# A change to a kernel

A Trainium2 kernel in Tile for eight cores. Each change is traced through the code before it is run; then its result is given, and at the end why.

## The inputs

From the reference program:

~~~python
kernel_name = 'mk_decoder_preln_d1_seqx_r4_e54141'
~~~

The reference program's inputs, by name, type and shape, before any split over the cores:

~~~text
x: bfloat16 [2, 512, 1024]
ctx_4096: bfloat16 [2, 1024, 1024]
L0_attn_Wq: bfloat16 [1024, 1024]
L0_attn_Wk: bfloat16 [1024, 256]
L0_attn_Wv: bfloat16 [1024, 256]
L0_attn_Wo: bfloat16 [1024, 1024]
L0_xattn_x1_scale: bfloat16 [1]
L0_xattn_x1_zp: bfloat16 [1]
L0_xattn_x2_scale: bfloat16 [1]
L0_xattn_x2_zp: bfloat16 [1]
L0_ffn_weight: bfloat16 [1024, 1024]
L0_ffn_bias: bfloat16 [1024]
~~~

## The kernel

This version passes the check below.

~~~python
import ml_dtypes
import numpy as np
import concourse.bass as bass
import concourse.tile as tile
from concourse import mybir
from concourse.libnrt import (
    PhysicalAddress,
    get_dma_mask_from_physical,
    logical_to_physical_core_id,
)
F32 = mybir.dt.float32
BF16 = mybir.dt.bfloat16
FP16 = mybir.dt.float16
I32 = mybir.dt.int32
I16 = mybir.dt.int16
U8 = mybir.dt.uint8
ALU = mybir.AluOpType
ACTF = mybir.ActivationFunctionType
AX = mybir.AxisListType
ENG = mybir.EngineType
T = 512
D = 1024
NT = 4
KT = 8
HD = 32
P = 128
EPS = 1e-5
CHUNKS = (256, 256, 256, 256)
PIECES = ((0, 0, 512), (1, 0, 256), (1, 256, 256))
SM_SCALE = 1.0 / float(np.sqrt(np.float32(HD)))
NORM2 = 72.0 * float(np.sqrt(HD))
def input_shard_spec():
    return {
        "x": ("core_a", None, None),
        "ctx_4096": ("core_a", ("core_b", "hbm"), None),
        "L0_attn_Wq": (None, ("core_b", "hbm")),
        "L0_attn_Wk": (None, ("core_b", "hbm")),
        "L0_attn_Wv": (None, ("core_b", "hbm")),
        "L0_ffn_weight": (("core_a", "core_b", "hbm"), None),
    }
def _rope_tables():
    inv = 1.0 / 500000.0 ** (np.arange(0, HD, 2, dtype=np.float32) / np.float32(HD))
    f = np.einsum("i,j->ij", np.arange(T, dtype=np.float32), inv.astype(np.float32))
    cos, sin = np.cos(f), np.sin(f)
    tab = np.concatenate([cos, cos, -sin, sin], axis=1).astype(np.float16)
    return np.ascontiguousarray(tab.reshape(NT, P, 2 * HD).transpose(1, 0, 2))
class _Peer:
    def __init__(self, arm):
        self.rank = arm.logical % 8
        self.base = arm.logical - self.rank
        self.node = arm.node_id_4
        self.phys = arm.pa.phys
    def to(self, r):
        ph = logical_to_physical_core_id(self.base + r, self.node, trn_type="TRN2")
        pa = PhysicalAddress.from_phys(ph)
        return pa.rid, pa.pnc, get_dma_mask_from_physical(self.phys, ph)
def _take(mask, taken, n):
    out = 0
    for e in range(16):
        if n and (mask & ~taken) >> e & 1:
            out |= 1 << e
            n -= 1
    assert n == 0
    return out
def kernel(tc: tile.TileContext, ins: dict, outs: list) -> None:
    nc = tc.nc
    x_d, c_d = ins["x"][0], ins["ctx_4096"][0]
    wq_d, wk_d, wv_d, wo_d = (ins["L0_attn_W" + s] for s in "qkvo")
    wf_d, bias_d = ins["L0_ffn_weight"], ins["L0_ffn_bias"]
    out_d = outs[0][:, :, :].rearrange("b t d -> (b t) d")
    rope_d = nc.inline_tensor(_rope_tables(), name="rope_tab")
    identh_d = nc.inline_tensor(np.eye(P, dtype=np.float16), name="identh_tab")
    identb_d = nc.inline_tensor(np.eye(P, dtype=np.float32).astype(ml_dtypes.bfloat16), name="identb_tab")
    with (
        tc.tile_pool(name="per", bufs=1) as per,
        tc.tile_pool(name="wk", bufs=2) as wk,
    ):
        x_sb = per.tile([P, NT, D], BF16, name="x_sb")
        wq = per.tile([P, KT, 256], BF16, name="wq")
        wkv = per.tile([P, 2, KT, 64], BF16, name="wkv")
        wo = per.tile([P, KT, D], BF16, name="wo")
        craw = per.tile([P, 2, D], BF16, name="craw")
        cu8 = per.tile([P, 2, D], U8, name="cu8")
        cq = per.tile([P, 4, 2, D], FP16, name="cq")
        cqu = per.tile([P, 4, 2, D], U8, name="cqu")
        nrm = per.tile([P, NT, 10], F32, name="nrm")
        wf = per.tile([P, D], BF16, name="wf")
        wfi = per.tile([P, D], I16, name="wfi")
        wfh = per.tile([P, D], FP16, name="wfh")
        wfT = per.tile([P, KT, P], FP16, name="wfT")
        wfA = per.tile([P, 8, KT, P], FP16, name="wfA")
        bias_b = per.tile([P, D], BF16, name="bias_b")
        bias_q = per.tile([P, D], I16, name="bias_q")
        xres = per.tile([P, D], BF16, name="xres")
        rope = per.tile([P, NT, 2 * HD], FP16, name="rope")
        ident_b = per.tile([P, P], BF16, name="ident_b")
        ident_h = per.tile([P, P], FP16, name="ident_h")
        sc4 = per.tile([P, 4], BF16, name="sc4")
        sc = per.tile([P, 8], F32, name="sc")
        ones_b = per.tile([P, P], BF16, name="ones_b")
        ncs = per.tile([P, 384], F32, name="ncs")
        eps_t = per.tile([P, 1], F32, name="eps_t")
        cst = per.tile([P, 2], F32, name="cst")
        vaug = per.tile([P, NT, 2, HD + 1], BF16, name="vaug")
        qkT = per.tile([P, 4, NT, P], BF16, name="qkT")
        ctxS = per.tile([P, NT, 2, P], BF16, name="ctxS")
        ctxR = per.tile([P, 4, 2, P], BF16, name="ctxR")
        x1 = per.tile([P, D], F32, name="x1")
        x2 = per.tile([P, D], F32, name="x2")
        xh = per.tile([P, D], FP16, name="xh")
        xc = per.tile([P, D], F32, name="xc")
        qT = per.tile([P, KT, P], FP16, name="qT")
        gath = [per.tile([P, 8, n], BF16, name=f"gath{i}") for i, n in enumerate(CHUNKS)]
        dum = per.tile([P, T], BF16, name="dum")
        def ld_x(t):
            nc.sync.dma_start(out=x_sb[:, t, :], in_=x_d[t * P : (t + 1) * P, :])
        ld_x(0)
        nc.sync.dma_start(out=wq[:], in_=wq_d[:, :].rearrange("(p k) n -> p k n", p=P))
        for i, w_d in enumerate((wk_d, wv_d)):
            nc.sync.dma_start(out=wkv[:, i, :, :], in_=w_d[:, :].rearrange("(p k) n -> p k n", p=P))
        ld_x(1)
        ld_x(2)
        ld_x(3)
        nc.scalar.dma_start(out=ident_b[:], in_=identb_d[:, :])
        nc.scalar.dma_start(out=ident_h[:], in_=identh_d[:, :])
        nc.scalar.dma_start(out=rope[:], in_=rope_d[:, :, :])
        for i, nm in enumerate(("x1_scale", "x1_zp", "x2_scale", "x2_zp")):
            nc.gpsimd.dma_start(
                out=sc4[:, i : i + 1], in_=ins["L0_xattn_" + nm][:].partition_broadcast(P)
            )
        nc.sync.dma_start(out=craw[:], in_=c_d.rearrange("(k p) n -> p k n", p=P))
        nc.sync.dma_start(out=wf[:], in_=wf_d[:, :])
        pid = nc.sync.partition_id()
        nc.sync.dma_start(out=xres[:], in_=x_d[bass.ds((pid & 3) * P, P), :])
        nc.sync.dma_start(out=wo[:], in_=wo_d[:, :].rearrange("(k p) n -> p k n", p=P))
        nc.sync.dma_start(out=bias_b[:], in_=bias_d[:].partition_broadcast(P))
        nc.scalar.preload_act_table_set("natural_log_exp_and_others")
        nc.vector.memset(eps_t[:], EPS)
        nc.vector.memset(cst[:, 0:1], float(np.log(256.0)))
        nc.vector.memset(cst[:, 1:2], -127.5 / 256.0)
        nc.vector.memset(dum[:], 0.0)
        nc.vector.memset(ones_b[:], 1.0)
        nc.vector.memset(vaug[:], 1.0)
        def prep_scalars():
            nc.vector.reciprocal(sc[:, 7:8], sc4[:, 0:1])
            nc.vector.reciprocal(sc[:, 2:3], sc4[:, 2:3])
            nc.gpsimd.tensor_scalar(sc[:, 1:2], sc4[:, 1:2], 1024.0, None, ALU.add)
            nc.gpsimd.tensor_copy(sc[:, 3:4], sc4[:, 3:4])
            nc.gpsimd.tensor_tensor(sc[:, 4:5], sc4[:, 0:1], sc4[:, 2:3], ALU.mult)
            nc.gpsimd.tensor_scalar(sc[:, 5:6], sc[:, 1:2], -1.0, None, ALU.mult)
            nc.gpsimd.tensor_scalar(sc[:, 6:7], sc4[:, 3:4], -1.0, None, ALU.mult)
            nc.scalar.activation(sc[:, 0:1], sc[:, 7:8], ACTF.Ln)
        def ln_stats(srcs):
            st = wk.tile([P, len(srcs), 6], F32, name="bnst", bufs=4)
            for i, s in enumerate(srcs):
                nc.vector.bn_stats(st[:, i, :], s)
            mv = wk.tile([P, 2], F32, name="mv", bufs=4)
            nc.vector.bn_aggr(mv[:], st[:])
            rs = wk.tile([P, 1], F32, name="rs", bufs=4)
            nc.scalar.activation(rs[:], mv[:, 1:2], ACTF.Ln, bias=eps_t[:])
            nc.scalar.activation(rs[:], rs[:], ACTF.Exp, scale=-0.5)
            return mv, rs
        with tc.collective(
            replica_groups=[list(range(8))],
            shared_outs=[wfA[:], ctxR[:], cqu[:]] + [g[:] for g in gath],
            sems=11,
        ) as cc:
            s_wf, s_ctx = cc.sems[0], cc.sems[1]
            s_cq = cc.sems[2]
            s_out = cc.sems[3:11]
            def tile_attention(ps):
                sq = wk.tile([P, NT, 10, HD], BF16, name="sq", bufs=1)
                raw_t, cs_t, rp_t = {}, {}, {}
                r_t, tp_t, st_t, rs_t, xn_t, xT_t, mm_t, qk_t, s_t, pt_t, pv_t, cx_t = {}, {}, {}, {}, {}, {}, {}, {}, {}, {}, {}, {}
                def warm(n):
                    wt = ps.tile([P, 384], F32, name="mm", bufs=1)
                    for _ in range(n):
                        nc.tensor.matmul(
                            wt[:], lhsT=dum[:, 0:P], rhs=dum[:, 0:384], start=True, stop=True
                        )
                def stat_a(t):
                    st_t[t] = wk.tile([P, 2, 6], F32, name="bnst", bufs=4)
                    nc.vector.bn_stats(st_t[t][:, 0, :], x_sb[:, t, 0:512])
                def stat_b(t, now=True):
                    nc.vector.bn_stats(st_t[t][:, 1, :], x_sb[:, t, 512:1024])
                    mv = wk.tile([P, 2], F32, name="mv", bufs=4)
                    nc.vector.bn_aggr(mv[:], st_t[t][:])
                    rs = wk.tile([P, 1], F32, name="rs", bufs=4)
                    rs_t[t] = mv, rs
                    if now:
                        rstd_x(t)
                def rstd_x(t):
                    mv, rs = rs_t[t]
                    nc.scalar.activation(rs[:], mv[:, 1:2], ACTF.Ln, bias=eps_t[:])
                    nc.scalar.activation(rs[:], rs[:], ACTF.Exp, scale=-0.5)
                def norm(t):
                    mv, rs = rs_t[t]
                    xn_t[t] = wk.tile([P, D], BF16, name="xn", bufs=1)
                    nc.vector.tensor_scalar(
                        xn_t[t][:], x_sb[:, t, :], mv[:, 0:1], rs[:], ALU.subtract, ALU.mult
                    )
                def trans(t):
                    xv = (xn_t[t][:] if t in xn_t else x_sb[:, t, :]).rearrange("p (a k) -> p k a", k=KT)
                    xT_t[t] = wk.tile([P, KT, P], BF16, name="xT", bufs=3)
                    tp_t[t] = []
                    for k0, n in ((0, 4), (4, 4)) if t == 0 else ((0, 8),):
                        tp = ps.tile([P, n, P], BF16, name="tp", bufs=2)
                        for k in range(n):
                            nc.tensor.transpose(tp[:, k, :], xv[:, k0 + k, :], ident_b[:])
                        tp_t[t].append((tp, k0, n))
                def trans_ev(t, *engs):
                    for (tp, k0, n), eng in zip(tp_t[t], engs):
                        eng(xT_t[t][:, k0 : k0 + n, :], tp[:])
                def colsum(c0, c1):
                    if c0 == 0:
                        cs_t[0] = ps.tile([P, 2, T], F32, name="s", bufs=2)
                    for k in range(KT):
                        w = wq[:, k, :] if c0 == 0 else wkv[:, :, k, :]
                        nc.tensor.matmul(
                            cs_t[0][:, 0, c0:c1], lhsT=ones_b[:], rhs=w,
                            start=(k == 0), stop=(k == KT - 1),
                        )
                def colsum_ev():
                    nc.scalar.mul(ncs[:], cs_t[0][:, 0, 0:384], -1.0)
                def qkv_q(t, k0=0, k1=KT):
                    if k0 == 0:
                        mm_t[t] = ps.tile([P, 384], F32, name="pv" if t == 1 else "mm", bufs=1)
                    for k in range(k0, k1):
                        nc.tensor.matmul(
                            mm_t[t][:, 0:256], lhsT=xT_t[t][:, k, :], rhs=wq[:, k, :],
                            start=(k == 0), stop=(k == KT - 1),
                        )
                def qkv_kv(t):
                    for k in range(KT):
                        nc.tensor.matmul(
                            mm_t[t][:, 256:384], lhsT=xT_t[t][:, k, :], rhs=wkv[:, :, k, :],
                            start=(k == 0), stop=(k == KT - 1),
                        )
                def evac_n(t):
                    qk_t[t] = wk.tile([P, 384], BF16, name="qk")
                    nc.scalar.copy(qk_t[t][:], mm_t[t][:])
                    rp_t[t] = rope[:, t, :]
                    nc.gpsimd.tensor_copy(
                        vaug[:, t, :, 0:HD], qk_t[t][:, 320:384].rearrange("p (g d) -> p g d", g=2)
                    )
                def evac(t):
                    mv, rs = rs_t[t]
                    qk_t[t] = wk.tile([P, 384], BF16, name="qk")
                    nc.vector.scalar_tensor_tensor(
                        qk_t[t][:], ncs[:], mv[:, 0:1], mm_t[t][:], ALU.mult, ALU.add
                    )
                def scale_v(t):
                    nc.gpsimd.tensor_scalar(
                        vaug[:, t, :, 0:HD], qk_t[t][:, 320:384].rearrange("p (g d) -> p g d", g=2),
                        rs_t[t][1][:], None, ALU.mult,
                    )
                def scale_rope(t):
                    rp_t[t] = wk.tile([P, 2 * HD], BF16, name="rp")
                    nc.gpsimd.tensor_scalar(rp_t[t][:], rope[:, t, :], rs_t[t][1][:], None, ALU.mult)
                def norm_sq(t):
                    raw = qk_t[t][:]
                    nc.vector.tensor_tensor(sq[:, t, :, :], raw, raw, ALU.mult)
                def norm_sum(t):
                    nc.vector.tensor_reduce(nrm[:, t, :], sq[:, t, :, :], AX.X, ALU.add)
                def ropes(t):
                    qk = qk_t[t][:, 0:320].rearrange("p (a b c) -> p a b c", b=2, c=16)
                    cosb = rp_t[t][:, 0:HD].unsqueeze(1).to_broadcast([P, 10, HD])
                    r1 = wk.tile([P, 10, HD], BF16, name="r1")
                    r2 = wk.tile([P, 10, 2, 16], BF16, name="r2")
                    nc.vector.tensor_tensor(
                        r1[:], qk.rearrange("p a b c -> p a (b c)"), cosb, ALU.mult
                    )
                    for hf in range(2):
                        sb = rp_t[t][:, HD + 16 * hf : HD + 16 * hf + 16]
                        sb = sb.unsqueeze(1).to_broadcast([P, 10, 16])
                        nc.vector.tensor_tensor(r2[:, :, hf, :], qk[:, :, 1 - hf, :], sb, ALU.mult)
                    qr = wk.tile([P, 10, HD], BF16, name="qr", bufs=4)
                    nc.vector.tensor_tensor(
                        qr[:], r1[:], r2[:].rearrange("p a b c -> p a (b c)"), ALU.add
                    )
                    qk_t[t] = qr
                def qtrans(t):
                    tq = ps.tile([P, 4, P], BF16, name="tp", bufs=2)
                    for i in range(4):
                        if i < 2:
                            nc.tensor.transpose(
                                tq[:, i, :],
                                qk_t[t][:, 4 * i : 4 * i + 4, :].rearrange("p h d -> p (h d)"), ident_b[:],
                            )
                        else:
                            for c in range(0, P, HD):
                                nc.tensor.transpose(
                                    tq[c : c + HD, i, :], qk_t[t][:, 6 + i, :], ident_b[:],
                                    tile_position=(0, c),
                                )
                    nc.vector.tensor_copy(qkT[:, :, t, :], tq[:])
                def scores(t, j, last=False):
                    g, hh = divmod(j, 2)
                    w = (t + 1) * P
                    s = ps.tile([P, 2, T], F32, name="s", bufs=2)
                    for i in range(t + 1):
                        for h2 in range(2):
                            r = 32 * (2 * hh + h2)
                            nc.tensor.matmul(
                                s[:, h2, i * P : (i + 1) * P],
                                lhsT=qkT[r : r + 32, 2 + g, i, :],
                                rhs=qkT[r : r + 32, g, t, :],
                                start=True, stop=True, tile_position=(r, 0),
                            )
                    pt = wk.tile([P, 2, T], BF16, name="pt", bufs=16)
                    if last:
                        nc.scalar.activation(pt[:, :, w - P : w], s[:, :, w - P : w], ACTF.Exp, scale=SM_SCALE)
                        nc.scalar.activation(pt[:, :, 0 : w - P], s[:, :, 0 : w - P], ACTF.Exp, scale=SM_SCALE)
                    else:
                        nc.scalar.activation(pt[:, :, 0:w], s[:, :, 0:w], ACTF.Exp, scale=SM_SCALE)
                    nc.gpsimd.affine_select(
                        pt[:, :, t * P : w], pt[:, :, t * P : w],
                        pattern=[[0, 2], [1, P]], compare_op=ALU.is_ge, fill=0.0,
                        base=0, channel_multiplier=-1,
                    )
                    pt_t[t, j] = pt
                def values(t, j):
                    g, hh = divmod(j, 2)
                    if j == 0:
                        bank = "mm" if t % 2 else "pv"
                        pv_t[t, 0] = pv_t[t, 1] = ps.tile([P, 8, HD + 1], F32, name=bank, bufs=1)
                    if (t, j) == (NT - 1, 2):
                        pv_t[t, 1] = ps.tile([P, 8, HD + 1], F32, name="pv", bufs=1)
                    for h2 in range(2):
                        for i in range(t + 1):
                            nc.tensor.matmul(
                                pv_t[t, g][:, 2 * j + h2, :],
                                lhsT=pt_t[t, j][:, h2, i * P : (i + 1) * P],
                                rhs=vaug[:, i, g, :],
                                start=(i == 0), stop=(i == t),
                            )
                def context(t, gs=(0, 2)):
                    g0, g1 = gs
                    pv = pv_t[t, g0][:, 4 * g0 : 4 * g1, :]
                    rl = wk.tile([P, 8], F32, name="rl", bufs=3)
                    rl = rl[:, 4 * g0 : 4 * g1]
                    nc.vector.reciprocal(rl.unsqueeze(2), pv[:, :, HD : HD + 1])
                    if t not in cx_t:
                        cx_t[t] = wk.tile([P, 2, P], BF16, name="cx")
                    nc.vector.tensor_tensor(
                        cx_t[t][:, g0:g1, :].rearrange("p g (h d) -> p (g h) d", d=HD),
                        pv[:, :, 0:HD], rl.unsqueeze(2).to_broadcast([P, 4 * (g1 - g0), HD]), ALU.mult,
                    )
                def context_t(t, gs=(0, 2)):
                    g0, g1 = gs
                    tcx = ps.tile([P, 2, P], BF16, name="tp", bufs=2)
                    for g in range(g0, g1):
                        nc.tensor.transpose(tcx[:, g, :], cx_t[t][:, g, :], ident_b[:])
                    nc.vector.tensor_copy(ctxS[:, t, g0:g1, :], tcx[:, g0:g1, :])
                def in_range():
                    g1 = wk.tile([P, NT * 10], BF16, name="g1")
                    nc.vector.tensor_scalar(
                        g1[:], nrm[:].rearrange("p t h -> p (t h)"), NORM2, None, ALU.is_le
                    )
                    cnt = ps.tile([1, NT * 10], F32, name="tp", bufs=2)
                    nc.tensor.matmul(cnt[:], lhsT=ones_b[:, 0:1], rhs=g1[:], start=True, stop=True)
                    return cnt
                def count(cnt):
                    ok = wk.tile([1, 1], I32, name="ok")
                    with nc.allow_low_precision("counts up to 5120"):
                        nc.vector.tensor_reduce(ok[:], cnt[:], AX.X, ALU.add)
                    return ok
                def exact_attention():
                    mask = per.tile([P, NT, T], BF16, name="mask")
                    nc.gpsimd.memset(mask[:], 0.0)
                    nc.gpsimd.affine_select(
                        mask[:], mask[:], pattern=[[P, NT], [-1, T]], compare_op=ALU.is_ge,
                        fill=-1e30, base=0, channel_multiplier=1,
                    )
                    qkf = qkT[:].rearrange("p g t q -> p (g t) q")
                    with tc.For_i(0, 2 * NT) as m:
                        g, t = (m >> 2) & 1, m & 3
                        q = wk.tile([P, 1, P], BF16, name="qx")
                        k = wk.tile([P, 1, NT, P], BF16, name="kx")
                        v = wk.tile([P, NT, 1, HD + 1], BF16, name="vx")
                        nc.vector.tensor_copy(q[:], qkf[:, bass.ds(m, 1), :])
                        nc.vector.tensor_copy(v[:], vaug[:, :, bass.ds(g, 1), :])
                        nc.vector.tensor_copy(k[:], qkT[:, bass.ds(((m >> 2) & 1) + 2, 1), :, :])
                        pv = ps.tile([P, 4, HD + 1], F32, name="pv", bufs=1)
                        for hh in range(2):
                            s = ps.tile([P, 2, T], F32, name="s", bufs=2)
                            for h2 in range(2):
                                r = 32 * (2 * hh + h2)
                                nc.tensor.matmul(
                                    s[:, h2, :], lhsT=q[r : r + 32, 0, :],
                                    rhs=k[r : r + 32, 0, :, :].rearrange("p t q -> p (t q)"),
                                    start=True, stop=True, tile_position=(r, 0),
                                )
                            sm = wk.tile([P, 2, T], F32, name="sm", bufs=1)
                            mk = mask[:, bass.ds(t, 1), :]
                            nm = wk.tile([P, 2], F32, name="nmax")
                            for h2 in range(2):
                                nc.vector.scalar_tensor_tensor(
                                    sm[:, h2, :], s[:, h2, :], SM_SCALE, mk[:, 0, :], ALU.mult, ALU.add
                                )
                            nc.vector.tensor_reduce(nm[:], sm[:], AX.X, ALU.max)
                            nc.vector.tensor_scalar(nm[:], nm[:], -1.0, None, ALU.mult)
                            pe = wk.tile([P, 2, T], BF16, name="pe", bufs=1)
                            tp = ps.tile([P, 2, NT, P], BF16, name="tp", bufs=2)
                            for h2 in range(2):
                                nc.scalar.activation(
                                    pe[:, h2, :], sm[:, h2, :], ACTF.Exp, bias=nm[:, h2 : h2 + 1]
                                )
                                for i in range(NT):
                                    nc.tensor.transpose(
                                        tp[:, h2, i, :], pe[:, h2, i * P : (i + 1) * P], ident_b[:]
                                    )
                            pT = wk.tile([P, 2, NT, P], BF16, name="pT", bufs=1)
                            nc.vector.tensor_copy(pT[:], tp[:])
                            for h2 in range(2):
                                for i in range(NT):
                                    nc.tensor.matmul(
                                        pv[:, 2 * hh + h2, :], lhsT=pT[:, h2, i, :],
                                        rhs=v[:, i, 0, :],
                                        start=(i == 0), stop=(i == NT - 1),
                                    )
                        rl = wk.tile([P, 4], F32, name="rlx")
                        nc.vector.reciprocal(rl[:].unsqueeze(2), pv[:, :, HD : HD + 1])
                        cx = wk.tile([P, 4, HD], BF16, name="cxx")
                        nc.vector.tensor_tensor(
                            cx[:], pv[:, :, 0:HD], rl[:].unsqueeze(2).to_broadcast([P, 4, HD]), ALU.mult
                        )
                        tcx = ps.tile([P, P], BF16, name="tp", bufs=2)
                        nc.tensor.transpose(tcx[:], cx[:].rearrange("p h d -> p (h d)"), ident_b[:])
                        nc.vector.tensor_copy(
                            ctxS[:, bass.ds(m & 3, 1), bass.ds(g, 1), :],
                            tcx[:].unsqueeze(1).unsqueeze(1),
                        )
                def ffn_bias():
                    nc.gpsimd.tensor_scalar(bias_q[:], bias_b[:], 256.0, 0.0, ALU.mult, ALU.add)
                def ffn_weight():
                    nc.vector.tensor_scalar(wfi[:], wf[:], 256.0, 0.0, ALU.mult, ALU.add)
                    nc.vector.tensor_copy(wfh[:], wfi[:])
                def ffn_weight_t():
                    tw = ps.tile([P, KT, P], FP16, name="tp", bufs=2)
                    for k in range(KT):
                        nc.tensor.transpose(tw[:, k, :], wfh[:, k * P : (k + 1) * P], ident_h[:])
                    return tw
                def ffn_weight_ev(tw):
                    nc.scalar.copy(wfT[:], tw[:])
                def ctx_quant(k):
                    nc.gpsimd.tensor_scalar(
                        cu8[:, k, :], craw[:, k, :], sc[:, 2:3], sc[:, 3:4], ALU.mult, ALU.add
                    )
                def ctx_conv(i, eng):
                    dst, src = cq[:, i // 2, i % 2, :], cqu[:, i // 2, i % 2, :]
                    if eng is nc.scalar:
                        eng.activation(dst, src, ACTF.Identity, bias=sc[:, 6:7])
                    else:
                        eng.tensor_scalar(dst, src, sc[:, 6:7], None, ALU.add)
                def ctx_send():
                    for arm in tc.SwitchCoreId([ENG.Pool], n=256):
                        me = _Peer(arm)
                        half = me.rank - me.rank % 4
                        taken, trs = 0, []
                        for j in range(4):
                            rid, pnc, mask = me.to(half + j)
                            m = _take(mask, taken, 4)
                            taken |= m
                            trs.append(
                                bass.RemoteDMATransfer(
                                    dma_engine_mask=m,
                                    srcs=[cu8[:].rearrange("p k n -> p (k n)")],
                                    dsts=[
                                        bass.Dst(
                                            cqu[:, me.rank % 4, :, :].rearrange("p k n -> p (k n)"),
                                            rid=rid, pnc=pnc, write_sem=s_cq.sem,
                                        )
                                    ],
                                )
                            )
                        cc.remote_dma_fused(trs)
                    cc.wait_inc(s_cq, 16, acquire=[cqu[:]])
                def sc2(t, j, last=False):
                    scores(t, j)
                    scores(t, j + 1, last)
                def val2(t, j):
                    values(t, j)
                    values(t, j + 1)
                act, dve = nc.scalar.copy, nc.vector.tensor_copy
                warm(10)
                stat_a(0)
                stat_b(0)
                norm(0)
                colsum(0, 256)
                trans(0)
                trans_ev(0, dve, act)
                colsum(256, 384)
                stat_a(1)
                stat_b(1, False)
                colsum_ev()
                trans(1)
                qkv_q(0)
                qkv_kv(0)
                trans_ev(1, act)
                rstd_x(1)
                scale_rope(1)
                stat_a(2)
                stat_b(2, False)
                trans(2)
                evac_n(0)
                qkv_q(1)
                trans_ev(2, act)
                ropes(0)
                stat_a(3)
                qkv_kv(1)
                qtrans(0)
                rstd_x(2)
                prep_scalars()
                scale_rope(2)
                ctx_quant(0)
                evac(1)
                qkv_q(2, 0, 4)
                sc2(0, 0)
                qkv_q(2, 4, 8)
                sc2(0, 2)
                scale_v(1)
                qkv_kv(2)
                trans(3)
                trans_ev(3, act)
                ropes(1)
                stat_b(3, False)
                evac(2)
                qtrans(1)
                qkv_q(3, 0, 4)
                sc2(1, 0)
                rstd_x(3)
                scale_rope(3)
                ctx_quant(1)
                ctx_send()
                scale_v(2)
                qkv_q(3, 4, 8)
                ropes(2)
                sc2(1, 2)
                qtrans(2)
                qkv_kv(3)
                norm_sq(0)
                norm_sum(0)
                evac(3)
                scale_v(3)
                sc2(2, 0)
                val2(0, 0)
                ropes(3)
                val2(0, 2)
                qtrans(3)
                sc2(2, 2)
                ffn_weight()
                context(0)
                val2(1, 0)
                sc2(3, 0)
                val2(1, 2)
                norm_sq(1)
                norm_sum(1)
                context(1)
                scores(3, 2)
                val2(2, 0)
                context_t(0)
                norm_sq(2)
                norm_sum(2)
                scores(3, 3, True)
                val2(2, 2)
                norm_sq(3)
                norm_sum(3)
                context(2)
                context_t(1)
                cnt = in_range()
                tw = ffn_weight_t()
                ok = count(cnt)
                values(3, 0)
                values(3, 1)
                context(3, (0, 1))
                values(3, 2)
                context_t(2)
                values(3, 3)
                context(3, (1, 2))
                context_t(3, (0, 1))
                context_t(3, (1, 2))
                ffn_weight_ev(tw)
                ok = nc.values_load(
                    ok[0:1, 0:1], engines=[ENG.PE, ENG.Activation, ENG.DVE, ENG.Pool, ENG.SP],
                    min_val=0, max_val=P * NT * 10,
                )
                with tc.If(ok < P * NT * 10):
                    exact_attention()
                ffn_bias()
                for i, eng in enumerate((act, dve, act, dve, act, dve, act, dve)):
                    ctx_conv(i, nc.scalar if eng is act else nc.vector)
                warm(4)
            with (
                tc.tile_pool(name="psA", bufs=1, space=bass.MemoryType.PSUM) as ps,
                tc.manual_schedule(engines={ENG.PE, ENG.Activation, ENG.DVE, ENG.Pool}),
            ):
                tile_attention(ps)
            for arm in tc.SwitchCoreId([ENG.Pool], n=256):
                me = _Peer(arm)
                half = me.rank - me.rank % 4
                taken, trs = 0, []
                for j in range(4):
                    rid, pnc, mask = me.to(half + j)
                    m = _take(mask, taken, 4)
                    taken |= m
                    trs.append(
                        bass.RemoteDMATransfer(
                            dma_engine_mask=m,
                            srcs=[ctxS[:, j, :, :].rearrange("p g q -> p (g q)")],
                            dsts=[
                                bass.Dst(
                                    ctxR[:, me.rank % 4, :, :].rearrange("p g q -> p (g q)"),
                                    rid=rid, pnc=pnc, write_sem=s_ctx.sem,
                                )
                            ],
                        )
                    )
                cc.remote_dma_fused(trs)
            cc.wait_inc(s_ctx, 16, acquire=[ctxR[:]])
            inc = cc.remote_dma_broadcast_einops(
                wfA[:].rearrange("p r k o -> p r (k o)"), wfT[:].rearrange("p k o -> p (k o)"),
                remote_sem=s_wf, repeat="R p f -> S p R f",
            )
            cc.wait_inc(s_wf, inc, acquire=[wfA[:]])
            def warm(n):
                for _ in range(n):
                    nc.tensor.matmul(wtile[:], lhsT=dum[:, 0:P], rhs=dum[:], start=True, stop=True)
            def pipeline(items, *stages):
                for i in range(max(n for n, _ in stages) + len(items)):
                    for n, stage in stages:
                        if 0 <= i - n < len(items):
                            stage(*items[i - n])
            def rstd(st, bias):
                mv = wk.tile([P, 2], F32, name="mv", bufs=4)
                nc.vector.bn_aggr(mv[:], st[:])
                rs = wk.tile([P, 1], F32, name="rs", bufs=4)
                nc.scalar.activation(rs[:], mv[:, 1:2], ACTF.Ln, bias=eps_t[:])
                nc.scalar.activation(rs[:], rs[:], ACTF.Exp, scale=-0.5, bias=bias)
                return mv, rs
            with (
                tc.tile_pool(name="psB", bufs=1, space=bass.MemoryType.PSUM, reuse_waits="tile") as ps,
                tc.manual_schedule(engines={ENG.PE, ENG.Activation, ENG.DVE}),
            ):
                wtile = ps.tile([P, T], F32, name="wt", bufs=1)
                a = [ps.tile([P, T], F32, name="acc", bufs=5) for _ in PIECES]
                st = wk.tile([P, len(PIECES), 6], F32, name="bnst2", bufs=2)
                for i, (n, c0, w) in enumerate(PIECES):
                    nc.tensor.matmul(
                        a[i][:, 0:w], lhsT=ident_b[:],
                        rhs=xres[:, n * T + c0 : n * T + c0 + w], start=True, stop=False,
                    )
                    for k in range(KT):
                        nc.tensor.matmul(
                            a[i][:, 0:w], lhsT=ctxR[:, k // 2, k % 2, :],
                            rhs=wo[:, k, n * T + c0 : n * T + c0 + w],
                            start=False, stop=(k == KT - 1),
                        )
                    nc.vector.bn_stats(st[:, i, :], a[i][:, 0:w])
                    if i < 2:
                        nc.scalar.copy(x1[:, n * T + c0 : n * T + c0 + w], a[i][:, 0:w])
                warm(6)
                mv, rs = rstd(st, sc[:, 0:1])
                nc.scalar.copy(x1[:, n * T + c0 : n * T + c0 + w], a[i][:, 0:w])
                b = [ps.tile([P, T], F32, name="acc", bufs=5) for _ in PIECES]
                tq2 = ps.tile([P, KT, P], FP16, name="tp", bufs=2)
                kk = ((0, 2), (2, 5), (5, 8))
                def center2(k0, k1):
                    cs = slice(k0 * P, k1 * P)
                    nc.vector.tensor_scalar(xc[:, cs], x1[:, cs], mv[:, 0:1], None, ALU.subtract)
                def quant2(k0, k1):
                    cs = slice(k0 * P, k1 * P)
                    nc.vector.tensor_scalar(xh[:, cs], xc[:, cs], rs[:], sc[:, 1:2], ALU.mult, ALU.add)
                def clip2(k0, k1):
                    cs = slice(k0 * P, k1 * P)
                    nc.vector.tensor_scalar(xh[:, cs], xh[:, cs], 1024.0, 1279.0, ALU.max, ALU.min)
                    for k in range(k0, k1):
                        nc.tensor.transpose(tq2[:, k, :], xh[:, k * P : (k + 1) * P], ident_h[:])
                    nc.scalar.activation(
                        qT[:, k0:k1, :], tq2[:, k0:k1, :], ACTF.Identity, bias=sc[:, 5:6]
                    )
                def mm2(k0, k1):
                    for k in range(k0, k1):
                        nc.tensor.matmul(
                            b[0][:], lhsT=qT[:, k, :], rhs=cq[:, k // 2, k % 2, 0:T],
                            start=(k == 0), stop=(k == KT - 1),
                        )
                pipeline(kk, (0, center2), (1, quant2), (1, clip2), (2, mm2))
                st = wk.tile([P, len(PIECES), 6], F32, name="bnst2", bufs=2)
                for i, (n, c0, w) in enumerate(PIECES):
                    cs = slice(n * T + c0, n * T + c0 + w)
                    for k in range(KT):
                        if i:
                            nc.tensor.matmul(
                                b[i][:, 0:w], lhsT=qT[:, k, :], rhs=cq[:, k // 2, k % 2, cs],
                                start=(k == 0), stop=(k == KT - 1),
                            )
                    nc.vector.scalar_tensor_tensor(
                        x2[:, cs], b[i][:, 0:w], sc[:, 4:5], x1[:, cs], ALU.mult, ALU.add
                    )
                    nc.vector.bn_stats(st[:, i, :], x2[:, cs])
                warm(6)
                mv, rs = rstd(st, cst[:, 0:1])
                xi = per.tile([P, D], I16, name="xi")
                xT3 = per.tile([P, KT, P], FP16, name="xT3")
                tq3 = ps.tile([P, KT, P], FP16, name="tp", bufs=2)
                f = [ps.tile([P, T], F32, name="acc", bufs=5) for _ in CHUNKS]
                def ffn(c, k):
                    o0 = sum(CHUNKS[:c])
                    nc.tensor.matmul(
                        f[c][:, 0 : CHUNKS[c]], lhsT=xT3[:, k, :],
                        rhs=wfA[:, o0 // P : (o0 + CHUNKS[c]) // P, k, :],
                        start=(k == 0), stop=(k == KT - 1),
                    )
                def center3(k0, k1):
                    cs = slice(k0 * P, k1 * P)
                    nc.vector.tensor_scalar(xc[:, cs], x2[:, cs], mv[:, 0:1], None, ALU.subtract)
                def quant3(k0, k1):
                    cs = slice(k0 * P, k1 * P)
                    nc.vector.tensor_scalar(xi[:, cs], xc[:, cs], rs[:], None, ALU.mult)
                def clip3(k0, k1):
                    cs = slice(k0 * P, k1 * P)
                    nc.vector.tensor_copy(xh[:, cs], xi[:, cs])
                    for k in range(k0, k1):
                        nc.tensor.transpose(tq3[:, k, :], xh[:, k * P : (k + 1) * P], ident_h[:])
                    nc.scalar.copy(xT3[:, k0:k1, :], tq3[:, k0:k1, :])
                def mm3(k0, k1):
                    for k in range(k0, k1):
                        ffn(0, k)
                pipeline(kk, (0, center3), (1, quant3), (1, clip3), (2, mm3))
                for c, w in enumerate(CHUNKS):
                    o0 = sum(CHUNKS[:c])
                    cs = slice(o0, o0 + w)
                    if c:
                        for k in range(KT):
                            ffn(c, k)
                    o1 = wk.tile([P, w], I16, name=f"o1{w}")
                    nc.scalar.activation(
                        o1[:], f[c][:, 0:w], ACTF.Identity,
                        bias=cst[:, 1:2], scale=1.0 / 256.0,
                    )
                    o2 = wk.tile([P, w], I16, name=f"o2{w}")
                    nc.vector.tensor_tensor(o2[:], o1[:], bias_q[:, cs], ALU.add)
                    nc.vector.scalar_tensor_tensor(
                        gath[c][:, 0, :], o2[:], 1.0 / 256.0, x2[:, cs], ALU.mult, ALU.add
                    )
            for arm in tc.SwitchCoreId([ENG.Pool, ENG.SP], n=256):
                me = _Peer(arm)
                for c, w in enumerate(CHUNKS):
                    o0 = sum(CHUNKS[:c])
                    if me.rank:
                        rid, pnc, mask = me.to(0)
                        cc.remote_dma(
                            gath[c][:, me.rank, :], gath[c][:, 0, :],
                            remote_sem=s_out[2 * c + me.rank // 4],
                            pid=pnc, routing_id=rid, dma_engine_mask=_take(mask, 0, 8),
                        )
                    else:
                        for h in range(2):
                            cc.wait_inc(
                                s_out[2 * c + h], 8 * (3 + h), acquire=[gath[c][:, 4 * h : 4 * h + 4, :]]
                            )
                            nc.sync.dma_start(
                                out=out_d[h * T : (h + 1) * T, o0 : o0 + w].rearrange(
                                    "(r p) n -> p r n", p=P
                                ),
                                in_=gath[c][:, 4 * h : 4 * h + 4, :],
                            )
~~~

## The check

Each version is built for the chip and then run in the instruction-level simulator with its race detector on. The run must end, and the outputs must be finite and agree with the reference within bounds. A version can fail by a data race, a semaphore race, a deadlock, NaN or inf, wrong values, a read of memory that it has not written, or a refusal by the build. The simulator fills memory that was never written with NaN and refuses most reads of bytes that still belong to an earlier tile. Tile gives a tile its slot at its first write; tiles of one tag take their slots in the order in which the code first writes them, while other ready work may be reordered; a deadlock over slots is found when the kernel is built.

## Change 1, to the kernel above

~~~diff
--- before.py
+++ after.py
@@ -224,7 +224,7 @@
                     nc.scalar.mul(ncs[:], cs_t[0][:, 0, 0:384], -1.0)
                 def qkv_q(t, k0=0, k1=KT):
                     if k0 == 0:
-                        mm_t[t] = ps.tile([P, 384], F32, name="pv" if t == 1 else "mm", bufs=1)
+                        mm_t[t] = ps.tile([P, 384], F32, name="pv" if t % 2 else "mm", bufs=1)
                     for k in range(k0, k1):
                         nc.tensor.matmul(
                             mm_t[t][:, 0:256], lhsT=xT_t[t][:, k, :], rhs=wq[:, k, :],
@@ -322,10 +322,10 @@
                 def values(t, j):
                     g, hh = divmod(j, 2)
                     if j == 0:
-                        bank = "mm" if t % 2 else "pv"
+                        bank = "pv" if t % 2 else "mm"
                         pv_t[t, 0] = pv_t[t, 1] = ps.tile([P, 8, HD + 1], F32, name=bank, bufs=1)
                     if (t, j) == (NT - 1, 2):
-                        pv_t[t, 1] = ps.tile([P, 8, HD + 1], F32, name="pv", bufs=1)
+                        pv_t[t, 1] = ps.tile([P, 8, HD + 1], F32, name="mm", bufs=1)
                     for h2 in range(2):
                         for i in range(t + 1):
                             nc.tensor.matmul(
@@ -520,9 +520,11 @@
                 qkv_q(2, 4, 8)
                 sc2(0, 2)
                 scale_v(1)
-                qkv_kv(2)
+                ctx_quant(1)
+                ctx_send()
                 trans(3)
                 trans_ev(3, act)
+                qkv_kv(2)
                 ropes(1)
                 stat_b(3, False)
                 evac(2)
@@ -531,46 +533,49 @@
                 sc2(1, 0)
                 rstd_x(3)
                 scale_rope(3)
-                ctx_quant(1)
-                ctx_send()
                 scale_v(2)
                 qkv_q(3, 4, 8)
                 ropes(2)
-                sc2(1, 2)
                 qtrans(2)
                 qkv_kv(3)
                 norm_sq(0)
                 norm_sum(0)
+                sc2(1, 2)
                 evac(3)
                 scale_v(3)
                 sc2(2, 0)
+                ropes(3)
                 val2(0, 0)
-                ropes(3)
+                qtrans(3)
+                norm_sq(1)
+                norm_sum(1)
+                norm_sq(2)
+                norm_sum(2)
+                norm_sq(3)
+                norm_sum(3)
                 val2(0, 2)
-                qtrans(3)
                 sc2(2, 2)
+                cnt = in_range()
                 ffn_weight()
                 context(0)
+                ok = count(cnt)
                 val2(1, 0)
                 sc2(3, 0)
                 val2(1, 2)
-                norm_sq(1)
-                norm_sum(1)
                 context(1)
                 scores(3, 2)
+                context_t(0)
                 val2(2, 0)
-                context_t(0)
-                norm_sq(2)
-                norm_sum(2)
                 scores(3, 3, True)
                 val2(2, 2)
-                norm_sq(3)
-                norm_sum(3)
                 context(2)
                 context_t(1)
-                cnt = in_range()
                 tw = ffn_weight_t()
-                ok = count(cnt)
+                ffn_weight_ev(tw)
+                ok = nc.values_load(
+                    ok[0:1, 0:1], engines=[ENG.PE, ENG.Activation, ENG.DVE, ENG.Pool, ENG.SP],
+                    min_val=0, max_val=P * NT * 10,
+                )
                 values(3, 0)
                 values(3, 1)
                 context(3, (0, 1))
@@ -580,11 +585,6 @@
                 context(3, (1, 2))
                 context_t(3, (0, 1))
                 context_t(3, (1, 2))
-                ffn_weight_ev(tw)
-                ok = nc.values_load(
-                    ok[0:1, 0:1], engines=[ENG.PE, ENG.Activation, ENG.DVE, ENG.Pool, ENG.SP],
-                    min_val=0, max_val=P * NT * 10,
-                )
                 with tc.If(ok < P * NT * 10):
                     exact_attention()
                 ffn_bias()
~~~

### Trace

1. The hunks, in order.
 - `qkv_q`: tag becomes `"pv" if t % 2 else "mm"`, so t=3 moves from `mm` to `pv`.
 - `values`: even t now uses `mm`, odd t uses `pv`, and the second tile at (3,2) uses `mm`.
 - `ctx_quant(1)` and `ctx_send()` move up, before `trans(3)`; `qkv_kv(2)` moves after `trans_ev(3, act)`.
 - `sc2(1, 2)` moves after `norm_sum(0)`; `ropes(3)` precedes `val2(0, 0)`; all `norm_*`, `in_range` and `count` move earlier.
 - `context_t(0)` moves before `val2(2, 0)`; `ffn_weight_ev(tw)` and `values_load` move before `values(3, 0)`. The old late copies are removed.

2. Tag `mm`, one slot, in first-write order: `warm(10)`, q0, q2, values 0, values 2, values (3,2), `warm(4)`. Does each holder's last reader precede the next writer?
 - q0 is read by `evac_n(0)`, before `qkv_q(2, 0, 4)`.
 - q2 is read by `evac(2)`, before `val2(0, 0)`.
 - Values 0 is read by `context(0)`, before `val2(2, 0)`.
 - Values 2 is read by `context(2)`, before `values(3, 2)`.
 - `context(3, (1, 2))` precedes `warm(4)`.
 No holder waits on something later.

3. Tag `pv`: q1, q3, values 1, values (3,0), then the loop tile of `exact_attention`. `evac(1)` precedes `qkv_q(3, 0, 4)`; `evac(3)` precedes `val2(1, 0)`; `context(1)` precedes `values(3, 0)`; `context(3, (0, 1))` precedes the `If`. Closed as well. Banks: `mm` 1, `pv` 1, `tp` 2, `s` 2×2, giving 8 of 8 as before.

4. Does the split at t=3 read the right columns? `values(3, 0)` and `values(3, 1)` fill columns 0..3 of the `pv` tile. `values(3, 2)` and `(3, 3)` fill columns 4..7 of the `mm` tile. `context` reads `4 * g0 : 4 * g1` of `pv_t[t, g0]`, so 0:4 and 4:8 are exactly those written. DVE reading `pv` while PE writes `mm` is two banks, which the Trainium skill's PSUM page allows.

5. Accumulation: the same page says `first_mm` clears bits over the whole bank. For q2 the 0:256 group ends at k=7 in `qkv_q(2, 4, 8)`; `qkv_kv(2)` starts later with `start=(k == 0)`. The q group never adds again, so the delayed kv group does no harm. For q3, `qkv_q(3, 4, 8)` finishes before `qkv_kv(3)`.

6. Moved `trans(3)` before `qkv_kv(2)`: `xT` has three slots. xT3 takes the slot of xT0, whose readers `qkv_q(0)` and `qkv_kv(0)` are long past; `qkv_kv(2)` still reads xT2. `evac(2)` follows both in the code.

7. `ctx_send` earlier: are both halves of `cu8` written? `ctx_quant(0)` came after `prep_scalars()`, and `ctx_quant(1)` stands right before the send. `cqu` has no earlier local access; its readers, `ctx_conv`, come after `cc.wait_inc(s_cq, 16, acquire=[cqu[:]])`. Four senders with four engines each give 16. Every core sends before it waits, and no work ahead of a send needs a peer's `cqu`, so there is no cross-core cycle. Pool work such as `scale_rope(3)` may only be delayed.

8. Norms: `norm_sq(t)` reads `qk_t[t]`, which `ropes` rebinds to `qr`. Is any norm now before its rope? `norm_sq(1..3)` follow `ropes(3)`, and `qr` has `bufs=4`, so all four remain. `scale_v(3)` still precedes `ropes(3)`, needed for its 320:384 slice. All four `norm_sum` precede `in_range`, so `nrm` is fully written.

9. Tag `tp`, two slots: qtrans(2), qtrans(3), cnt, context_t(0), context_t(1), tw, context_t(2), then the two of t=3. `cnt` is read by `count`, which follows `context(0)` on DVE; that needs `val2(0, 2)`, already ahead of the `cnt` matmul on PE. `context_t(0)` and `(1)` are copied out before `tw` or `context_t(2)` needs their slots. `ffn_weight_ev(tw)` is now earlier, which frees `tw` sooner. No cycle.

10. Tag `cx`, two slots: cx2 needs `context_t(0)`, which precedes `context(2)`; cx3 needs `context_t(1)`, which precedes `context(3, (0, 1))`. Tag `rp`: rp3 needs `ropes(1)`, before `scale_rope(3)`. `pt` has 16 slots for 16 score tiles. `s` tiles are each emptied by ACT exps in code order; `sc2(1, 2)` needs only qkT 0 and 1.

11. `values_load` early: `ok` is written by `count`, after `context(0)`. On PE the load sits after the `cnt` matmul, on DVE after `count`, on ACT after `ffn_weight_ev`; none waits on a later instruction. The value is unchanged until `tc.If`, and no control block lies between. Whether holding the registers longer matters is not shown; five single values are few.

12. No fault follows from any step. The riskiest new access is `values(0, 0)` taking `mm`, closed by `evac(2)` ahead of it; next is `values(3, 2)` in `mm`, closed by `context(2)`. The forecast is a pass.

Verdict before the run: it passes the check (chance of passing: 90 in 100).

### Result

The version passed the check.

## Why change 1 passed

A near version deadlocked:

~~~text
concourse.bass_interp.DeadlockException: Deadlock detected!
Tile tp_1057 (needed by I-1022, BassTileConditionalBlock from kernel.py::587) is waiting for a slot of tag 'tp' (without tag= or offset=, a tile's tag is its name) of pool 'psA' (bufs=2); only 1 of that tag's slots is held (by tp_948), but this control-flow block can't start until as many are free as its body uses.
If the tiles on a line above must be live at the same time, raise bufs= for their tag or give some of them another tag.
Core 0, ins I-1116, InstTensorScalarPtr from kernel.py::435 deadlocked waiting for instruction I-1022, BassTileConditionalBlock from kernel.py::587 to start in instruction I-1116
[cut]
~~~

From that version to this one:

~~~diff
--- before.py
+++ after.py
@@ -572,4 +572,5 @@
                 context_t(1)
                 tw = ffn_weight_t()
+                ffn_weight_ev(tw)
                 ok = nc.values_load(
                     ok[0:1, 0:1], engines=[ENG.PE, ENG.Activation, ENG.DVE, ENG.Pool, ENG.SP],
@@ -588,5 +589,4 @@
                     exact_attention()
                 ffn_bias()
-                ffn_weight_ev(tw)
                 for i, eng in enumerate((act, dve, act, dve, act, dve, act, dve)):
                     ctx_conv(i, nc.scalar if eng is act else nc.vector)
~~~

The `tp` tag of `psA` has `bufs=2`, and the body of `with tc.If(ok < P * NT * 10):` allocates from it: `exact_attention` makes `tp` tiles for the transposed probabilities and for `tcx`. The deciding rule comes from the message: a control-flow block "can't start until as many are free as its body uses".

One of the two slots was held and the block still could not start, so its body needs both, and every earlier `tp` tile must have its last reader before the `If`. The change moves `ffn_weight_ev(tw)`, the only reader of the tile from `ffn_weight_t()`, up to directly after `tw = ffn_weight_t()`. The copy to `wfT` then ends `tw` ahead of the block. The `context_t(3, ...)` tiles are also copied to `ctxS` before it.

The near version put `ffn_weight_ev(tw)` after `ffn_bias()`, behind the `If`. The block waited for a slot of `tp` held by `tp_948`, which must be `tw`, the only `tp` tile whose reader stood behind the block. The message names one held slot, and a later `InstTensorScalarPtr`, likely that of `ffn_bias`, waiting for the block to start. Moving that one line removes the cycle. The kernel before the change also had the copy before the `If`.

The bank swap holds separately: `evac(2)` and `evac(3)` read the projections out before `val2(0, 0)` and `val2(1, 0)` reuse `mm` and `pv`.

On a chip. No chip run of this version is shown, and a pass in the simulator leaves that open.

The trace in hindsight. The forecast was right. Steps 2, 3, 8 and 9 carried it: the tag order, the bank count of 8, and the norms after the ropes recount correctly. Step 9 reached the deciding line, "`ffn_weight_ev(tw)` is now earlier, which frees `tw` sooner", but tested it only against later `tp` tiles, never against the slots that the `If` body needs; step 3 listed that body only for `pv`.

Step 1 is false in "all `norm_*`, `in_range` and `count` move earlier": the lines `norm_sq(0)` and `norm_sum(0)` stay in place, and only those of tiles 1 to 3 move. Step 10 is loose in "`s` tiles are each emptied by ACT exps": the first `s` tile, that of `colsum`, is emptied by the `nc.scalar.mul` of `colsum_ev`, which changes nothing in the verdict.

Step 11's "five single values are few" was a guess about registers; the pass settles it for this build.

To carry over. When a read-out is moved near a Tile `If`, check for each tag the body uses that enough earlier tiles have their last reader before the block to leave as many slots free as the body uses, which here is all of them; straight-line reuse of that tag being sound does not show this.
